# A change to a kernel

A Trainium2 kernel in raw Bass. Each change is traced through the code before it is run; then its result is given, and at the end why.

## The inputs

From the reference program:

~~~python
kernel_name = 'mk_xattn_ffn_d1_seqx_r4_ae4b90'
~~~

The reference program's inputs, by name, type and shape:

~~~text
x: float32 [4, 512, 512]
ctx_512: float32 [4, 512, 128]
L0_xattn_W0: float32 [8, 128, 64]
L0_xattn_a_self0: float32 [8, 64]
L0_xattn_a_neigh0: float32 [8, 64]
L0_xattn_b0: float32 [8, 64]
L0_xattn_W1: float32 [8, 512, 64]
L0_xattn_a_self1: float32 [8, 64]
L0_xattn_a_neigh1: float32 [8, 64]
L0_xattn_b1: float32 [8, 64]
L0_ffn_W1: float32 [2048, 512]
L0_ffn_W2: float32 [512, 2048]
~~~

## The kernel

This version passes the check below. Parts that the changes do not touch are left out, as marked.

~~~python
import concourse.bass as bass
from concourse import mybir
from contextlib import ExitStack
FP32 = mybir.dt.float32
FP16 = mybir.dt.float16
BF16 = mybir.dt.bfloat16
ALU = mybir.AluOpType
ACT = mybir.ActivationFunctionType
AX = mybir.AxisListType
P = 128
G, N, F_IN = 4, 512, 128
H, F_OUT = 8, 64
D = H * F_OUT
FF = 2048
RT = N // P
NT = G * RT
KD = D // P
KF = FF // P
FC = FF // D
HK = KF // 2
LRELU_ALPHA = 0.2
MASK_VAL = -10000000000.0
EPS = 1e-5
QMAX = 127.0
QMIN_SCALE = 1e-5
ROUND16 = 1536.0
class Chain:
    def __init__(self, eng, sem, base=0):
        self.eng, self.sem, self.base, self.n = eng, sem, base, 0
    def __call__(self, ins):
        self.add(ins)
        self.eng.wait_ge(self.sem, self.base + self.n)
    def add(self, ins):
        self.n += 1
        ins.then_inc(self.sem, 1)
def general_attention(nc, A, x2, ident, sb, pb, sem):
# ... lines 37 to 41 left out
    W = [sb("gp_gat_w0", [P, 1, D], FP32), sb("gp_gat_w1", [P, KD, D], FP32)]
# ... lines 43 to 64 left out
    t_dram = nc.dram_tensor("t_scratch", [H, N], FP32)
# ... lines 66 to 69 left out
    const_in, x_in, t_out, t_in = sem("g_const_in"), sem("g_x_in"), sem("g_t_out"), sem("g_t_in")
    chain, v_ready, var_ready, rstd_ready, mask_ready = (sem(s) for s in (
        "g_chain", "g_v_ready", "g_var_ready", "g_rstd_ready", "g_mask_ready"))
# ... lines 73 to 77 left out
    half_set = sem("g_half_set")
    KC = [1, KD]
    TPL = H * RT
    with nc.Block() as block:
        @block.sync
        def _(sp):
# ... lines 84 to 89 left out
            with sp.Fori(0, G) as g:
                sp.wait_ge(x2_ready, 1 + g)
                sp.dma_start(xg[:], x_v[bass.ds(g, 1)].rearrange("o p t d -> (o p) t d")).then_inc(x_in, 16)
                sp.dma_start(ctxT[:, 0, :], A["ctxT"][bass.ds(g, 1)].rearrange("o f n -> (o f) n")).then_inc(x_in, 16)
                for l in range(2):
                    sp.wait_ge(st_ready, 2 * g + l + 1)
# ... lines 96 to 98 left out
        @block.gpsimd
        def _(pool):
            nc.gpsimd.memset(half[:], -0.5).then_inc(half_set, 1)
            pool.wait_ge(half_set, 1)
            with pool.Fori(0, G) as g:
                pool.wait_ge(var_ready, g + 1)
                nc.gpsimd.tensor_tensor(rstd[:], tmp[:], half[:], ALU.pow).then_inc(rstd_ready, 1)
        @block.tensor
        def _(pe):
# ... lines 108 to 110 left out
            with pe.Fori(0, G) as g:
                pe.wait_ge(x_in, 32 * g + 32)
                for l in range(2):
                    XT = ctxT if l == 0 else hT
# ... lines 115 to 142 left out
                    with pe.Fori(0, H) as h:
                        pe.wait_ge(feat_ready, 12 * g + (RT if l == 0 else 3 * RT))
                        for t in range(RT):
                            k = t % 2
# ... lines 147 to 167 left out
        def _(act):
            act.sem_inc(p_ready, 1)
            act.sem_inc(pT_ready, 1)
            with act.Fori(0, G) as g:
                for l in range(2):
# ... lines 173 to 177 left out
                    for t in range(RT):
                        act.wait_ge(feat_mm, base + (0 if l == 0 else 2 * RT) + t + 1)
                        nc.scalar.copy(feat[:, t, :], psA[t % 2][:]).then_inc(feat_ready, 1)
                    with act.Fori(0, H) as h:
# ... lines 182 to 199 left out
        def _(dve):
# ... lines 201 to 215 left out
            with dve.Fori(0, G) as g:
                link = Chain(dve, chain, before + g * per_all)
                dve.wait_ge(x_in, 32 * g + 32)
                for t in range(RT):
                    link.add(nc.vector.bn_stats(st[:, t, :], xg[:, t, :]))
                dve.wait_ge(chain, link.base + link.n)
                link.add(nc.vector.memset(rest[:], 0.0))
                for t in range(RT):
                    link.add(nc.vector.bn_aggr(mv[:, t, :], st[:, t, :]))
                dve.wait_ge(chain, link.base + link.n)
                link(nc.vector.tensor_scalar(tmp[:], mv[:, :, 1], EPS, None, ALU.add))
                dve.sem_inc(var_ready, 1)
# ... lines 228 to 274 left out
def feed_forward(nc, A, x2, wq, wdeq, ident16, sb, pb, sem):
    w1q = wq[0][:].rearrange("p (c f) -> p c f", c=KD)
    w2q = wq[1][:].rearrange("p (c d) -> p c d", c=KF)
# ... lines 278 to 301 left out
    half_set, chain, xvar, xrstd, xq, xdq_ready = (sem(s) for s in (
        "f_half_set", "f_chain", "f_xvar", "f_xrstd", "f_xq", "f_xdq"))
# ... lines 304 to 306 left out
    with nc.Block() as block:
        @block.gpsimd
        def _(pool):
            nc.gpsimd.memset(nhalf[:], -0.5).then_inc(half_set, 1)
            pool.wait_ge(half_set, 1)
            with pool.Fori(0, G) as g:
                pool.wait_ge(xvar, g + 1)
                nc.gpsimd.tensor_tensor(xrs[:], xve[:], nhalf[:], ALU.pow).then_inc(xrstd, 1)
        @block.sync
        def _(sp):
            with sp.Fori(0, NT // 2) as k:
                for j in range(2):
                    sp.wait_ge(outr, 2 * k + j + 1)
                    sp.dma_start(out_v[:, bass.ds(2 * k + j, 1), :], res[:, j:j + 1, :]).then_inc(stored[j], 16)
            for j in range(2):
                sp.wait_ge(stored[j], 16 * (NT // 2))
        @block.tensor
        def _(pe):
            def transpose_x(g2, i2, n, first=False):
                pe.wait_ge(xq, g2 + 1)
                if not first:
                    pe.wait_ge(xqT_ready, n)
                for c in range(KD):
                    last = nc.tensor.transpose(ps_x[:, c * P:(c + 1) * P], q16_t(g2, i2)[:, c * P:(c + 1) * P], ident16[:])
                last.then_inc(xT, 1)
            def q16_t(g2, i2):
                k = g2 % 2 if isinstance(g2, int) else None
                if k is not None:
                    return q16[:, k, i2, :]
                return q16[:, bass.ds(g2 % 2, 1), i2, :].rearrange("p o d -> p (o d)")
            def hidden(n, j, first=False):
                pe.wait_ge(xqT_ready, n + 1)
                for c in range(FC):
                    if not (first and c < 2):
                        pe.wait_ge(silu, FC * n + c - 1)
                    for kc in range(KD):
                        last = nc.tensor.matmul(ps_1[c % 2][:], xqT[:, j, kc, :], w1q[:, kc, c * D:(c + 1) * D],
                                                start=(kc == 0), stop=(kc == KD - 1))
                    last.then_inc(f1, 1)
# ... lines 346 to 388 left out
        def _(act):
            def copy_xT(n, j, first=False):
                act.wait_ge(xT, n + 1)
                if not first:
                    act.wait_ge(f1, FC * (n - 1))
                nc.scalar.activation(xqT[:, j].rearrange("p c n -> p (c n)"), ps_x[:], ACT.Copy,
                                     bias=-ROUND16).then_inc(xqT_ready, 1)
            def silus(n, i, g, j, first=False):
                if i == 0:
                    act.wait_ge(xdq_ready, g + 1)
                if not first:
                    act.wait_ge(hq, n - 1)
                for c in range(FC):
                    act.wait_ge(f1, FC * n + c + 1)
                    nc.scalar.activation(hid[:, j, c * D:(c + 1) * D], ps_1[c % 2][:], ACT.Silu,
                                         scale=xdq[:, i:i + 1]).then_inc(silu, 1)
            def copy_hT(n, j):
                act.wait_ge(hT, 2 * n + 1)
                if not (isinstance(n, int) and n < 2):
                    act.wait_ge(f2, n - 1)
                nc.scalar.activation(hqT[:, j, 0:HK].rearrange("p c n -> p (c n)"), ps_h[0][:], ACT.Copy,
                                     bias=-ROUND16).then_inc(hqT_a, 1)
            copy_xT(0, 0, first=True)
            copy_xT(1, 1, first=True)
# ... lines 413 to 431 left out
        def _(dve):
            def dequant_x():
                nc.vector.tensor_scalar(xdq[:], xan[:], wdeq[:, 0:1], None, ALU.mult).then_inc(xdq_ready, 1)
            PER_X, PER_T = RT * 4 + 1 + 4, 4
            def prepare_x(g, link):
# ... lines 437 to 439 left out
                for t in range(RT):
                    link.add(nc.vector.bn_stats(xst[:, t, :], gx(t)))
                dve.wait_ge(chain, link.base + link.n)
                link.add(nc.vector.memset(rest[:], 0.0))
                for t in range(RT):
                    link.add(nc.vector.bn_aggr(xmv[:, t, :], xst[:, t, :]))
                dve.wait_ge(chain, link.base + link.n)
                for t in range(RT):
                    link.add(nc.vector.tensor_scalar(xc[:, t, :], gx(t), xmv[:, t, 0:1], None, ALU.subtract))
                dve.wait_ge(chain, link.base + link.n)
                for t in range(RT):
                    link.add(nc.vector.tensor_reduce(xam[:, t:t + 1], xc[:, t, :], AX.X, ALU.max,
                                                     apply_absolute_value=True))
                dve.wait_ge(chain, link.base + link.n)
                nc.vector.tensor_scalar(xve[:], xmv[:, :, 1], EPS, None, ALU.add).then_inc(xvar, 1)
                dve.wait_ge(xrstd, g + 1)
# ... lines 456 to 465 left out
                last.then_inc(xq, 1)
            def round_h(n, j, link, first=False):
                dve.wait_ge(silu, FC * (n + 1))
                link(nc.vector.tensor_reduce(ham[:, j, 0:1], hid[:, j, :], AX.X, ALU.max, apply_absolute_value=True))
                link(nc.vector.tensor_scalar(ham[:, j, 1:2], ham[:, j, 0:1], QMIN_SCALE, 1.0 / QMAX, ALU.max, ALU.mult))
                link(nc.vector.reciprocal(ham[:, j, 2:3], ham[:, j, 1:2]))
                link(nc.vector.tensor_scalar(ham[:, j, 3:4], ham[:, j, 1:2], wdeq[:, 1:2], None, ALU.mult))
                if not first:
                    dve.wait_ge(hT, 2 * (n - 1))
                nc.vector.tensor_scalar(h16[:, j, :], hid[:, j, :], ham[:, j, 2:3], ROUND16,
                                        ALU.mult, ALU.add).then_inc(hq, 1)
            def copy_hT(n, j, first=False):
                dve.wait_ge(hT, 2 * n + 2)
                if not first:
                    dve.wait_ge(f2, n - 1)
                nc.vector.tensor_scalar(hqT[:, j, HK:KF].rearrange("p c n -> p (c n)"), ps_h[1][:], -ROUND16, None,
                                        ALU.add).then_inc(hqT_b, 1)
            def result(n, j, first=False):
                dve.wait_ge(f2, n + 1)
                if not first:
                    dve.wait_ge(stored[j], 8 * (n - j))
                xv = x2[:, n, :] if isinstance(n, int) else x2[:, bass.ds(n, 1), :].rearrange("p o d -> p (o d)")
                nc.vector.scalar_tensor_tensor(out=res[:, j, :], in0=ps_2[:], scalar=ham[:, j, 3:4], in1=xv,
                                               op0=ALU.mult, op1=ALU.add).then_inc(outr, 1)
# ... lines 490 to 521 left out
def wait(eng, sem, value):
    if not isinstance(value, int) or value > 0:
        eng.wait_ge(sem, value)
def at(tensor, i):
    if isinstance(i, int):
        return tensor[:, i]
    return tensor[:, bass.ds(i, 1)].rearrange("p o d -> p (o d)")
def one_neighbour(nc, A, wq, wdeq, ident, ident16, verdict, sb, pb, sem):
    NS = 6
    PC = FF
    X = sb("x_all", [P, NT, D], FP32)
    raw = sb("w_raw", [P, NS, PC], FP32)
    slot = [[0, 1, 2, 3], [4, 5, 0, 1]]
    w16 = sb("w_rounded", [P, 2, PC], FP16)
    wsums = sb("w_sums", [P, 2, KD], FP32)
    wsum = sb("w_sum", [P, 2], FP32)
    wscale = sb("w_scale", [P, 2], FP32)
# ... lines 539 to 551 left out
    E = sb("elu_exp", [P, 2, D], FP32)
    hT = sb("hT", [P, KD, N], FP32)
    gb = sb("gat_out", [P, 2, D], FP32)
    junk = sb("squares", [P, D], FP32)
# ... lines 556 to 579 left out
    HA = 4 * H
# ... lines 581 to 583 left out
    NSQ = 11 + HA
# ... lines 585 to 587 left out
    small = sb("small", [1, 16], FP32)
    warm = sb("warm", [1, 2], FP32)
    bnd = sb("bound", [P, 1], FP32)
    rms = sb("rms", [P, NT], FP32)
    far = sb("far", [P, 2, NT], FP32)
    slack = sb("slack", [P, 1], FP32)
    a_rows = raw[0:HA, 4, 0:F_OUT]
    ps_x = pb("ps_x", [P, D], FP16)
    ps_1 = [pb(f"ps_1_{i}", [P, D], FP32) for i in range(2)]
    ps_h = [pb(f"ps_h_{i}", [P, HK * P], FP16) for i in range(2)]
    ps_2 = pb("ps_2", [P, D], FP32)
    ps_g = [pb(f"ps_g{i}", [P, D], FP32) for i in range(2)]
    idx_dram = nc.dram_tensor("idx_scratch", [NT * P, 1], mybir.dt.uint32)
    idx_v = idx_dram.ap().rearrange("(g p t) o -> p g (t o)", g=G, t=RT)
    ctx_rows = A["ctx"].rearrange("g n f -> (g n) f")
    x_v = A["x"].rearrange("g (p t) d -> p g (t d)", t=RT)
    out_v = A["out"].rearrange("g (p t) d -> p g (t d)", t=RT)
    ff_v = [A["ff1"].rearrange("(c p) f -> p c f", p=P), A["ff2"].rearrange("(c p) d -> p c d", p=P)]
    names = ("id_set ones_set sel_set half_set chain summed wtotal scaled rounded clipped wq_done idx_ready "
             "b1_ready yT_mm yT_cp h0_mm e0 h0_done g1_mm e1 g1_done sq_done x2_done xvar xrstd xq xdq_ready "
             "xT xqT_ready f1 silu hq hTt hqT_a hqT_b f2 outr asq_done norm_sq norm_ready n_mm pow_in pow_out "
             "c_ready warmed c_mm v_in v_mm verdict_ready pow2_in pow2_out").split()
    S = {n: sem("s_" + n) for n in names}
    (id_set, ones_set, sel_set, half_set, chain, summed, wtotal, scaled, rounded, clipped, wq_done, idx_ready,
     b1_ready, yT_mm, yT_cp, h0_mm, e0, h0_done, g1_mm, e1, g1_done, sq_done, x2_done, xvar, xrstd, xq, xdq_ready,
     xT, xqT_ready, f1, silu, hq, hTt, hqT_a, hqT_b, f2, outr, asq_done, norm_sq, norm_ready, n_mm, pow_in, pow_out,
     c_ready, warmed, c_mm, v_in, v_mm, verdict_ready, pow2_in, pow2_out) = (S[n] for n in names)
    x_in = [sem(f"s_x_in{g}") for g in range(G)]
    ff_in = [[sem(f"s_ff_in{i}_{c}") for c in range(KD)] for i in range(2)]
    w0_in, w1_in, b_in, ctx_in, row_in = (sem(f"s_{n}") for n in ("w0_in", "w1_in", "b_in", "ctx_in", "row_in"))
    idx_out, cg_in = [sem("s_idx_out0"), sem("s_idx_out")], sem("s_cg_in")
    idx2_in = [sem(f"s_idx2_in{t}") for t in range(RT)]
    stored = [sem(f"s_stored{i}") for i in range(2)]
    def store_places(eng, g):
        eng.dma_start(idx_v[:, g, :], idx[:, g * RT:(g + 1) * RT, :].rearrange("p t o -> p (t o)")).then_inc(idx_out[min(g, 1)], 16)
    def first_banks(g):
        if isinstance(g, int) and g == 0:
            return ps_1[0], [ps_g[1], ps_1[1], ps_g[0], ps_1[0]]
        return ps_g[0], [ps_g[1], ps_g[0], ps_g[1], ps_g[0]]
    with nc.Block() as block:
        @block.sync
        def _(sp):
            def load_x(g):
                sp.dma_start(X[:, g * RT:(g + 1) * RT, :].rearrange("p t d -> p (t d)"), x_v[:, g, :]).then_inc(x_in[g], 16)
            def load_piece(i, c):
                dst, src = raw[:, slot[i][c], :], ff_v[i]
                n = KD if i == 0 else KF
                src = src[:, c * n // KD:(c + 1) * n // KD, :].rearrange("p c f -> p (c f)") if i == 0 else \
                    src[:, c * n // KD:(c + 1) * n // KD, :]
                if i:
                    dst = dst.rearrange("p (c f) -> p c f", f=D)
                sp.dma_start(dst, src).then_inc(ff_in[i][c], 16)
# ... lines 640 to 643 left out
            load_piece(0, 0)
            sp.wait_ge(x_in[0], 16)
            load_piece(0, 1)
            sp.wait_ge(idx_out[0], 16)
# ... lines 648 to 657 left out
            for c in range(2, KD):
                sp.wait_ge(rounded, c - 1)
                sp.wait_ge(ff_in[1][c - 2], 16)
                load_piece(1, c)
# ... lines 662 to 664 left out
            load_x(3)
            sp.wait_ge(rounded, 3)
            sp.dma_start(raw[:, 2, :].rearrange("p (t f) -> p t f", f=F_IN),
                         A["ctx"].rearrange("g (t p) f -> p (g t) f", p=P)).then_inc(ctx_in, 16)
            sp.wait_ge(rounded, KD + 1)
            sp.dma_start(a_rows, A["a_rows"]).then_inc(row_in, 16)
            with sp.Fori(0, G) as g:
# ... lines 672 to 678 left out
        def _(pool):
            for n, i in enumerate((ident, ident16)):
                nc.gpsimd.memset(i[:], 0.0).then_inc(id_set, 1)
                pool.wait_ge(id_set, 2 * n + 1)
                nc.gpsimd.affine_select(out=i[:], in_=i[:], compare_op=ALU.not_equal, fill=1.0, base=0,
                                        pattern=[[-1, P]], channel_multiplier=1).then_inc(id_set, 1)
            nc.gpsimd.memset(nhalf[:], -0.5)
            nc.gpsimd.memset(warm[:], 0.0).then_inc(id_set, 1)
            nc.gpsimd.memset(phalf[:], 0.5).then_inc(half_set, 1)
            pool.wait_ge(half_set, 1)
            def second_places(g):
                if g:
                    pool.wait_ge(idx_ready, RT * (g + 1))
                    store_places(pool, g)
                    pool.wait_ge(idx_out[1], 16 * g)
                else:
                    pool.wait_ge(idx_out[0], 16)
                for t in range(RT):
                    n = RT * g + t
                    nc.gpsimd.indirect_dma_start(
                        out=idx2[:, n, :], out_offset=None, in_=idx_dram.ap(),
                        in_offset=bass.IndirectOffsetOnAxis(ap=idx[:, n, :], axis=0)).then_inc(idx2_in[t], 16)
            def gather(g):
                wait(pool, yT_mm, g)
                for t in range(RT):
                    pool.wait_ge(idx2_in[t], 16 * (g + 1))
                    nc.gpsimd.indirect_dma_start(
                        out=cg[:, t, :], out_offset=None, in_=ctx_rows,
                        in_offset=bass.IndirectOffsetOnAxis(ap=idx2[:, RT * g + t, :], axis=0)).then_inc(cg_in, 16)
            def add_x(n, j):
                pool.wait_ge(g1_done, n + 1)
                x = at(X, n)
                nc.gpsimd.tensor_tensor(x, x, gb[:, j, :], ALU.add).then_inc(x2_done, 1)
            def root(m):
                pool.wait_ge(xvar, m + 1)
                nc.gpsimd.tensor_tensor(xrs[:], xve[:], nhalf[:], ALU.pow).then_inc(xrstd, 1)
            second_places(0)
            gather(0)
            second_places(1)
            gather(1)
            for g in range(G):
                for t in range(RT):
                    if g and t == 2:
                        root(2 * g)
                        if g == 1:
                            second_places(2)
                    add_x(RT * g + t, t % 2)
                    if g == 0 and t == 2:
                        root(0)
                if g == 1:
                    gather(2)
                root(2 * g + 1)
                if g == 1:
                    second_places(3)
                    gather(3)
            pool.wait_ge(sq_done, NT)
            nc.gpsimd.tensor_scalar(rms[:], sumsq[:], 1.0 / N, EPS, ALU.mult, ALU.add).then_inc(pow2_in, 1)
            pool.wait_ge(pow2_in, 1)
            nc.gpsimd.tensor_tensor(rms[:], rms[:], phalf[:, 0:NT], ALU.pow).then_inc(pow2_out, 1)
            pool.wait_ge(pow_in, 1)
            nc.gpsimd.tensor_tensor(rt0[:], sq0[:], phalf[0:1, 0:NSQ], ALU.pow).then_inc(pow_out, 1)
        @block.tensor
        def _(pe):
            def weight_total(i):
                pe.wait_ge(summed, 2 * i + 2)
                nc.tensor.matmul(ps_2[:, i:i + 1], ones[:], wsum[:, i:i + 1], start=True, stop=True).then_inc(wtotal, 1)
            def gat_transpose(g):
                wait(pe, g1_done, RT * g)
                pe.wait_ge(cg_in, 16 * RT * (g + 1))
                for t in range(RT):
                    last = nc.tensor.transpose(first_banks(g)[0][:, t * P:(t + 1) * P], cg[:, t, :], ident[:])
                last.then_inc(yT_mm, 1)
            def gat_first(g, pieces=range(KD)):
                for c in pieces:
                    if c == 0:
                        pe.wait_ge(yT_cp, g + 1)
                    if c >= 2 and not (isinstance(g, int) and g == 0):
                        pe.wait_ge(h0_done, KD * g + c - 1)
                    nc.tensor.matmul(first_banks(g)[1][c][:], w0[:, c * P:(c + 1) * P], yT[:],
                                     start=True, stop=True).then_inc(h0_mm, 1)
            def gat_second(g, tiles):
                for t in tiles:
                    if t == 0:
                        pe.wait_ge(h0_done, KD * (g + 1))
                    if t >= 2:
                        pe.wait_ge(g1_done, RT * g + t - 1)
                    ps = ps_g[(t + 1) % 2]
                    nc.tensor.matmul(ps[:], sel[:], b1p[:], start=True, stop=False)
                    for c in range(KD):
                        last = nc.tensor.matmul(ps[:], hT[:, c, t * P:(t + 1) * P], w1[:, c, :],
                                                start=False, stop=(c == KD - 1))
                    last.then_inc(g1_mm, 1)
            def transpose_x(n, i):
                if i % 2 == 0:
                    pe.wait_ge(xq, n // 2 + 1 if isinstance(n, int) else (n - i) // 2 + i // 2 + 1)
                wait(pe, xqT_ready, n)
                for c in range(KD):
                    last = nc.tensor.transpose(ps_x[:, c * P:(c + 1) * P],
                                               q16[:, i // 2, i % 2, c * P:(c + 1) * P], ident16[:])
                last.then_inc(xT, 1)
            w1q = wq[0][:].rearrange("p (c f) -> p c f", c=KD)
            w2q = wq[1][:].rearrange("p (c d) -> p c d", c=KF)
            def hidden(n, j):
                pe.wait_ge(xqT_ready, n + 1)
                if isinstance(n, int) and n == 0:
                    pe.wait_ge(h0_done, KD)
                for c in range(FC):
                    wait(pe, silu, FC * n + c - 1)
                    for kc in range(KD):
                        last = nc.tensor.matmul(ps_1[c % 2][:], xqT[:, j, kc, :], w1q[:, kc, c * D:(c + 1) * D],
                                                start=(kc == 0), stop=(kc == KD - 1))
                    last.then_inc(f1, 1)
            def transpose_h(n, j):
                pe.wait_ge(hq, n + 1)
                for b, copied in enumerate((hqT_a, hqT_b)):
                    wait(pe, copied, n)
                    for c in range(HK):
                        k = b * HK + c
                        last = nc.tensor.transpose(ps_h[b][:, c * P:(c + 1) * P], h16[:, j, k * P:(k + 1) * P],
                                                   ident16[:])
                    last.then_inc(hTt, 1)
            def project(n, j, part):
                if part == 0:
                    wait(pe, outr, n)
                pe.wait_ge((hqT_a, hqT_b)[part], n + 1)
                for kc in range(part * HK, (part + 1) * HK):
                    last = nc.tensor.matmul(ps_2[:], hqT[:, j, kc, :], w2q[:, kc, :],
                                            start=(kc == 0), stop=(kc == KF - 1))
                if part == 1:
                    last.then_inc(f2, 1)
            def body(g, gat=True, final=False):
                for i in range(RT):
                    n = RT * g + i
                    transpose_h(n, i % 2)
                    if not (final and i == RT - 1):
                        hidden(n + 1, (i + 1) % 2)
                    if gat and i == 0:
                        gat_transpose(g + 1)
                        gat_first(g + 1, (0, 1))
                    if gat and i in (1, 2):
                        gat_second(g + 1, (2 * i - 2, 2 * i - 1))
                    if final and i == 2:
                        spread_bound()
                    project(n, i % 2, 0)
                    if final and i == RT - 1:
                        slack_row()
                    project(n, i % 2, 1)
                    if not (final and i >= 2):
                        transpose_x(n + 2, (i + 2) % RT)
                    if gat and i == 0:
                        gat_first(g + 1, (2, 3))
                    if final and i == 0:
                        norm_sums()
            def norm_sums():
                pe.wait_ge(norm_ready, 1)
                nc.tensor.matmul(ps_g[0][0:1, 0:10], ones[:, 0:1], norms[:, 1:11], start=True, stop=True)
                nc.tensor.transpose(ps_g[1][0:1, 0:P], norms[:, 0:1], ident[:])
                nc.tensor.transpose(ps_g[1][0:1, P:P + HA], asq[:], ident[0:HA, 0:HA]).then_inc(n_mm, 1)
            def spread_bound():
                pe.wait_ge(c_ready, 1)
                nc.tensor.matmul(ps_g[0][:, 16:17], ones[0:1, :], small[0:1, 8:9], start=True, stop=True).then_inc(c_mm, 1)
            def slack_row():
                pe.wait_ge(v_in, 1)
                nc.tensor.transpose(ps_g[1][0:1, 0:P], slack[:], ident[:]).then_inc(v_mm, 1)
            pe.wait_ge(id_set, 4)
            pe.wait_ge(ones_set, 1)
            pe.wait_ge(w0_in, 16)
            gat_transpose(0)
            gat_first(0)
            pe.wait_ge(w1_in, 16)
            pe.wait_ge(sel_set, 1)
            pe.wait_ge(b1_ready, 1)
            gat_second(0, (0,))
            weight_total(0)
            gat_second(0, (1, 2, 3))
            weight_total(1)
            transpose_x(0, 0)
            transpose_x(1, 1)
            pe.wait_ge(wq_done, KD)
            hidden(0, 0)
            pe.wait_ge(scaled, 2)
            body(0)
            with pe.Fori(1, G - 1) as g:
                body(g)
            body(G - 1, gat=False, final=True)
        @block.scalar
        def _(act):
            def sum_piece(i, c):
                act.wait_ge(ff_in[i][c], 16)
                wait(act, asq_done, KD * i + c)
                nc.scalar.activation(hid[:, 1, :], raw[:, slot[i][c], :], ACT.Abs,
                                     accum_out=wsums[:, i, c:c + 1]).then_inc(asq_done, 1)
            def round_piece(i, c):
                n = KD * i + c
                wait(act, wq_done, n - 1)
                nc.scalar.activation(w16[:, c % 2, :], raw[:, slot[i][c], :], ACT.Copy, scale=wscale[:, i:i + 1],
                                     bias=ROUND16).then_inc(rounded, 1)
            def copy_yT(g):
                act.wait_ge(yT_mm, g + 1)
                wait(act, h0_mm, KD * g)
                nc.scalar.copy(yT[:], first_banks(g)[0][:]).then_inc(yT_cp, 1)
            def gat_first(g, pieces=range(KD)):
                for c in pieces:
                    act.wait_ge(h0_mm, KD * g + c + 1)
                    if isinstance(g, int) and g == 0 and c >= 2:
                        act.wait_ge(h0_done, c - 1)
                    nc.scalar.activation(E[:, (c + 1) % 2, :], first_banks(g)[1][c][:], ACT.Exp,
                                         bias=b0T[:, c:c + 1]).then_inc(e0, 1)
            def warm_silu():
                nc.scalar.activation(warm[0:1, 1:2], warm[0:1, 0:1], ACT.Silu).then_inc(warmed, 1)
            def gat_second(g, tiles):
                for t in tiles:
                    act.wait_ge(g1_mm, RT * g + t + 1)
                    nc.scalar.activation(E[:, (t + 1) % 2, :], ps_g[(t + 1) % 2][:], ACT.Exp).then_inc(e1, 1)
            def squares(g, tiles=range(RT)):
                act.wait_ge(x_in[g], 16)
                for t in tiles:
                    n = RT * g + t
                    wait(act, sq_done, n)
                    nc.scalar.activation(junk[:], X[:, n, :], ACT.Square,
                                         accum_out=sumsq[:, n:n + 1]).then_inc(sq_done, 1)
            def copy_xT(n, j):
                act.wait_ge(xT, n + 1)
                wait(act, f1, FC * (n - 1))
                nc.scalar.activation(xqT[:, j].rearrange("p c n -> p (c n)"), ps_x[:], ACT.Copy,
                                     bias=-ROUND16).then_inc(xqT_ready, 1)
            def silus(n, i):
                if i % 2 == 0:
                    act.wait_ge(xdq_ready, (n - i) // 2 + i // 2 + 1)
                wait(act, hq, n - 1)
                for c in range(FC):
                    act.wait_ge(f1, FC * n + c + 1)
                    nc.scalar.activation(hid[:, i % 2, c * D:(c + 1) * D], ps_1[c % 2][:], ACT.Silu,
                                         scale=xdq[:, i // 2, i % 2:i % 2 + 1]).then_inc(silu, 1)
            def copy_hT(n, j):
                act.wait_ge(hTt, 2 * n + 1)
                wait(act, f2, n - 1)
                nc.scalar.activation(hqT[:, j, 0:HK].rearrange("p c n -> p (c n)"), ps_h[0][:], ACT.Copy,
                                     bias=-ROUND16).then_inc(hqT_a, 1)
            def body(g, gat=True, final=False, between=()):
                for i in range(RT):
                    n = RT * g + i
                    copy_hT(n, i % 2)
                    if not (final and i == RT - 1):
                        silus(n + 1, (i + 1) % RT)
                    if i < len(between):
                        between[i]()
                    if gat and i == 0:
                        copy_yT(g + 1)
                        gat_first(g + 1, (0, 1))
                    if gat and i in (1, 2):
                        gat_second(g + 1, (2 * i - 2, 2 * i - 1))
                    if gat and i > 0 and i < 3:
                        act.wait_ge(warmed, 3 * g + i + 1)
                        warm_silu()
                    if not (final and i >= 2):
                        copy_xT(n + 2, i % 2)
                    if gat and i == 0:
                        gat_first(g + 1, (2, 3))
                        act.wait_ge(warmed, 3 * g + i + 1)
                        warm_silu()
            def square(src, total):
                if len(src.shape) == 2:
                    out = junk[0:src.shape[0], 0:src.shape[1]]
                else:
                    out = junk[:, 0:src.shape[1] * src.shape[2]].rearrange("p (a b) -> p a b", b=src.shape[2])
                nc.scalar.activation(out, src, ACT.Square, accum_out=total).then_inc(norm_sq, 1)
            def square_ctx():
                act.wait_ge(ctx_in, 16)
                act.wait_ge(sq_done, 2 * RT)
                for n in range(NT):
                    wait(act, norm_sq, n)
                    square(raw[:, 2, n * F_IN:(n + 1) * F_IN], rown[:, n:n + 1])
            def square_weights():
                act.wait_ge(norm_sq, NT)
                square(w0[:], norms[:, 1:2])
                for h in range(H):
                    act.wait_ge(norm_sq, NT + 1 + h)
                    square(w1[:, :, h * F_OUT:(h + 1) * F_OUT], norms[:, 2 + h:3 + h])
                act.wait_ge(norm_sq, NT + 1 + H)
                square(b0T[:], norms[:, 10:11])
                act.wait_ge(row_in, 16)
                act.wait_ge(norm_sq, NT + 2 + H)
                square(a_rows, asq[:])
            def square_x():
                act.wait_ge(norm_sq, NT + 3 + H)
                squares(2)
                squares(3)
            act.wait_ge(id_set, 5)
            warm_silu()
            squares(0)
            act.wait_ge(idx_ready, RT)
            store_places(act, 0)
            for c in range(KD - 1):
                sum_piece(0, c)
            copy_yT(0)
            act.wait_ge(b_in, 32)
            gat_first(0)
            sum_piece(0, KD - 1)
            gat_second(0, (0,))
            act.wait_ge(scaled, 1)
            round_piece(0, 0)
            round_piece(0, 1)
            gat_second(0, (1,))
            round_piece(0, 2)
            round_piece(0, 3)
            gat_second(0, (2,))
            sum_piece(1, 0)
            sum_piece(1, 1)
            gat_second(0, (3,))
            sum_piece(1, 2)
            sum_piece(1, 3)
            copy_xT(0, 0)
            squares(1)
            copy_xT(1, 1)
            silus(0, 0)
            act.wait_ge(scaled, 2)
            for c in range(KD):
                round_piece(1, c)
            body(0, between=(lambda: None, square_ctx, square_weights, square_x))
            with act.Fori(1, G - 1) as g:
                body(g)
            body(G - 1, gat=False, final=True)
        @block.vector
        def _(dve):
            def index(n):
                link(nc.vector.max(top[:, n, :], X[:, n, :]))
                link(nc.vector.max_index(place[:, n % 2, :], top[:, n, :], X[:, n, :]))
                nc.vector.tensor_scalar(idx[:, n, :], place[:, n % 2, 0:1], float(N - 1), float(n // RT * N),
                                        ALU.min, ALU.add).then_inc(idx_ready, 1)
            def split_b1():
                dve.wait_ge(b_in, 32)
                link(nc.vector.memset(sel[:], 0.0))
                for k in range(3):
                    last = nc.vector.memset(sel[32 * k:32 * k + 1, :], 1.0)
                last.then_inc(sel_set, 1)
                link(nc.vector.tensor_copy(b1h[:, 0, :], b1[:]))
                link(nc.vector.tensor_tensor(b1r[:, 0, :], b1[:], b1h[:, 0, :], ALU.subtract))
                link(nc.vector.tensor_copy(b1h[:, 1, :], b1r[:, 0, :]))
                link(nc.vector.tensor_tensor(b1r[:, 1, :], b1r[:, 0, :], b1h[:, 1, :], ALU.subtract))
                link(nc.vector.tensor_copy(b1p[0:32, :], b1[0:32, :]))
                link(nc.vector.tensor_copy(b1p[32:64, :], b1r[32:64, 0, :]))
                nc.vector.tensor_copy(b1p[64:96, :], b1r[64:96, 1, :]).then_inc(b1_ready, 1)
            def weight_scale(i):
                dve.wait_ge(asq_done, KD * (i + 1))
                nc.vector.tensor_reduce(wsum[:, i:i + 1], wsums[:, i, :], AX.X, ALU.add).then_inc(summed, 2)
                dve.wait_ge(wtotal, i + 1)
                link(nc.vector.tensor_scalar(wdeq[:, i:i + 1], ps_2[:, i:i + 1], 1.0 / (D * FF), QMIN_SCALE,
                                             ALU.mult, ALU.max))
                nc.vector.reciprocal(wscale[:, i:i + 1], wdeq[:, i:i + 1]).then_inc(scaled, 1)
            def clip_piece(i, c):
                dve.wait_ge(rounded, KD * i + c + 1)
                link(nc.vector.tensor_scalar(w16[:, c % 2, :], w16[:, c % 2, :], ROUND16 - 1, ROUND16 + 1,
                                             ALU.max, ALU.min))
                nc.vector.tensor_scalar(wq[i][:, c * PC:(c + 1) * PC], w16[:, c % 2, :], -ROUND16, None,
                                        ALU.add).then_inc(wq_done, 1)
            def gat_first(g):
                for c in range(KD):
                    k = (c + 1) % 2
                    ps = first_banks(g)[1][c]
                    dve.wait_ge(e0, KD * g + c + 1)
                    link(nc.vector.tensor_scalar(E[:, k, :], E[:, k, :], 1.0, -1.0, ALU.min, ALU.add))
                    nc.vector.scalar_tensor_tensor(out=hT[:, c, :], in0=ps[:], scalar=b0T[:, c:c + 1],
                                                   in1=E[:, k, :], op0=ALU.add, op1=ALU.max).then_inc(h0_done, 1)
            def gat_second(g, tiles):
                for t in tiles:
                    n = RT * g + t
                    k = (t + 1) % 2
                    dve.wait_ge(e1, n + 1)
                    link(nc.vector.tensor_scalar(E[:, k, :], E[:, k, :], 1.0, -1.0, ALU.min, ALU.add))
                    wait(dve, x2_done, n - 1)
                    nc.vector.tensor_tensor(gb[:, t % 2, :], ps_g[k][:], E[:, k, :], ALU.max).then_inc(g1_done, 1)
            def statistics(g, q):
                dve.wait_ge(x2_done, RT * g + 2 * q + 2)
                for t in range(2):
                    link.add(nc.vector.bn_stats(xst[:, t, :], at(X, RT * g + 2 * q + t)))
                dve.wait_ge(chain, link.base + link.n)
                link.add(nc.vector.memset(rest[:], 0.0))
                for t in range(2):
                    link.add(nc.vector.bn_aggr(xmv[:, t, :], xst[:, t, :]))
                dve.wait_ge(chain, link.base + link.n)
                nc.vector.tensor_scalar(xve[:], xmv[:, :, 1], EPS, None, ALU.add).then_inc(xvar, 1)
                for t in range(2):
                    link.add(nc.vector.tensor_scalar(xc[:, t, :], at(X, RT * g + 2 * q + t), xmv[:, t, 0:1], None,
                                                     ALU.subtract))
                dve.wait_ge(chain, link.base + link.n)
                link(nc.vector.tensor_reduce(xam[:], xc[:], AX.X, ALU.max, apply_absolute_value=True))
            def round_x(g, q):
                dve.wait_ge(xrstd, 2 * g + q + 1)
                link(nc.vector.tensor_tensor(xan[:], xam[:], xrs[:], ALU.mult))
                link(nc.vector.tensor_scalar(xan[:], xan[:], QMIN_SCALE, 1.0 / QMAX, ALU.max, ALU.mult))
                link(nc.vector.reciprocal(xiv[:], xan[:]))
                link(nc.vector.tensor_tensor(xA[:], xiv[:], xrs[:], ALU.mult))
                wait(dve, silu, FC * (RT * (g - 1) + 2 * q + 2))
                nc.vector.tensor_scalar(xdq[:, q, :], xan[:], wdeq[:, 0:1], None, ALU.mult).then_inc(xdq_ready, 1)
                for t in range(2):
                    last = nc.vector.tensor_scalar(q16[:, q, t, :], xc[:, t, :], xA[:, t:t + 1], ROUND16,
                                                   ALU.mult, ALU.add)
                last.then_inc(xq, 1)
            def round_h(n, j):
                for c in range(FC):
                    dve.wait_ge(silu, FC * n + c + 1)
                    link.add(nc.vector.tensor_reduce(hmx[:, c:c + 1], hid[:, j, c * D:(c + 1) * D], AX.X, ALU.max,
                                                     apply_absolute_value=True))
                dve.wait_ge(chain, link.base + link.n)
                link(nc.vector.tensor_reduce(ham[:, j, 0:1], hmx[:], AX.X, ALU.max))
                link(nc.vector.tensor_scalar(ham[:, j, 1:2], ham[:, j, 0:1], QMIN_SCALE, 1.0 / QMAX, ALU.max, ALU.mult))
                link(nc.vector.reciprocal(ham[:, j, 2:3], ham[:, j, 1:2]))
                wait(dve, hTt, 2 * (n - 1))
                nc.vector.tensor_scalar(h16[:, j, :], hid[:, j, :], ham[:, j, 2:3], ROUND16,
                                        ALU.mult, ALU.add).then_inc(hq, 1)
            def copy_hT(n, j):
                dve.wait_ge(hTt, 2 * n + 2)
                wait(dve, f2, n - 1)
                nc.vector.tensor_scalar(hqT[:, j, HK:KF].rearrange("p c n -> p (c n)"), ps_h[1][:], -ROUND16, None,
                                        ALU.add).then_inc(hqT_b, 1)
            def result(n, j):
                link(nc.vector.tensor_scalar(ham[:, j, 3:4], ham[:, j, 1:2], wdeq[:, 1:2], None, ALU.mult))
                dve.wait_ge(f2, n + 1)
                wait(dve, stored[j], 8 * (n - j))
                nc.vector.scalar_tensor_tensor(out=res[:, j, :], in0=ps_2[:], scalar=ham[:, j, 3:4], in1=at(X, n),
                                               op0=ALU.mult, op1=ALU.add).then_inc(outr, 1)
            def body(g, gat=True, final=False, between=()):
                for i in range(RT):
                    n = RT * g + i
                    if not (isinstance(n, int) and n == 0):
                        result(n - 1, (i - 1) % 2)
                    copy_hT(n, i % 2)
                    if not (final and i == RT - 1):
                        round_h(n + 1, (i + 1) % 2)
                    if gat and i == 0:
                        gat_first(g + 1)
                    if gat and i in (1, 2):
                        gat_second(g + 1, (2 * i - 2, 2 * i - 1))
                    if gat and i in (1, 3):
                        statistics(g + 1, i // 2)
                        round_x(g + 1, i // 2)
                    if i < len(between):
                        between[i]()
            def norm_rows():
                dve.wait_ge(norm_sq, NT + 3 + H)
                nc.vector.tensor_reduce(norms[:, 0:1], rown[:], AX.X, ALU.max).then_inc(norm_ready, 1)
            def squared_norms():
                dve.wait_ge(n_mm, 1)
                link.add(nc.vector.tensor_reduce(sq0[:, 0:1], ps_g[1][0:1, 0:P], AX.X, ALU.max))
                link.add(nc.vector.tensor_copy(sq0[:, 1:2], ps_g[0][0:1, 9:10]))
                link.add(nc.vector.tensor_copy(sq0[:, 2:10], ps_g[0][0:1, 1:9]))
                link.add(nc.vector.tensor_copy(sq0[:, 10:11], ps_g[0][0:1, 0:1]))
                link(nc.vector.tensor_copy(sq0[:, 11:NSQ], ps_g[1][0:1, P:P + HA]))
                dve.sem_inc(pow_in, 1)
# ... lines 1129 to 1141 left out
            def row_slack():
                dve.wait_ge(c_mm, 1)
                dve.wait_ge(pow2_out, 1)
                link(nc.vector.tensor_scalar(bnd[:], ps_g[0][:, 16:17], 2.0 ** -18, None, ALU.add))
                link(nc.vector.tensor_scalar(far[:, 0, :], top[:, :, 0], -1.0, None, ALU.mult))
                link(nc.vector.tensor_tensor(far[:, 0, :], far[:, 0, :], top[:, :, 0], ALU.max))
                link(nc.vector.tensor_scalar(far[:, 0, :], far[:, 0, :], 2.0 ** -19, None, ALU.mult))
                link(nc.vector.scalar_tensor_tensor(out=far[:, 0, :], in0=rms[:], scalar=bnd[:], in1=far[:, 0, :],
                                                    op0=ALU.mult, op1=ALU.add))
                link(nc.vector.tensor_tensor(far[:, 1, :], top[:, :, 0], top[:, :, 1], ALU.subtract))
                link(nc.vector.tensor_tensor(far[:, 1, :], far[:, 1, :], far[:, 0, :], ALU.subtract))
                nc.vector.tensor_reduce(slack[:], far[:, 1, :], AX.X, ALU.min).then_inc(v_in, 1)
            link = Chain(dve, chain)
            link.add(nc.vector.memset(ones[:], 1.0))
            dve.wait_ge(chain, link.n)
            dve.sem_inc(ones_set, 1)
            dve.wait_ge(x_in[0], 16)
            for t in range(RT):
                index(t)
            split_b1()
            dve.wait_ge(x_in[1], 16)
            for t in range(RT):
                index(RT + t)
            dve.wait_ge(w0_in, 16)
            gat_first(0)
            weight_scale(0)
            gat_second(0, (0,))
            clip_piece(0, 0)
            clip_piece(0, 1)
            gat_second(0, (1,))
            clip_piece(0, 2)
            clip_piece(0, 3)
            gat_second(0, (2,))
            statistics(0, 0)
            gat_second(0, (3,))
            round_x(0, 0)
            statistics(0, 1)
            weight_scale(1)
            round_x(0, 1)
            round_h(0, 0)
            for c in range(KD):
                clip_piece(1, c)
            dve.wait_ge(x_in[2], 16)
            def index_rest(n):
                index(n)
                if n == 2 * RT + 2:
                    dve.wait_ge(x_in[3], 16)
                index(n + 1)
            body(0, between=[lambda t=t: index_rest(2 * (RT + t)) for t in range(RT)])
            norm_rows()
            base = link.n
            per_g = RT * (FC + 4) + KD + RT + 2 * (2 + 1 + 2 + 2 + 1) + 2 * 4
            with dve.Fori(1, G - 1) as g:
                link = Chain(dve, chain, base + (g - 1) * per_g)
                body(g)
                assert link.n == per_g, (link.n, per_g)
            link = Chain(dve, chain, base + (G - 2) * per_g)
            body(G - 1, gat=False, final=True, between=(squared_norms, bound, row_slack))
            dve.wait_ge(v_mm, 1)
            link(nc.vector.tensor_reduce(small[:, 9:10], ps_g[1][0:1, 0:P], AX.X, ALU.min))
            nc.vector.tensor_scalar(verdict[:], small[:, 9:10], 0.0, None, ALU.is_gt).then_inc(verdict_ready, 1)
            result(NT - 1, (NT - 1) % 2)
            dve.wait_ge(verdict_ready, 1)
def attention_and_feed_forward(nc, A):
    with ExitStack() as ctx:
        def scope(c):
            return (lambda n, s, d: c.enter_context(nc.sbuf_tensor(n, s, d)),
                    lambda n, s, d: c.enter_context(nc.psum_tensor(n, s, d)),
                    lambda n: c.enter_context(nc.semaphore(n)))
# ... lines 1211 to 1225 left out
def kernel(**inputs):
# ... lines 1227 to 1246 left out
    ap = {k: nc.dram_tensor(f"in_{k}", v.shape, mybir.dt.from_np(v.dtype), kind="ExternalInput").ap()
          for k, v in arrays.items()}
    out = nc.dram_tensor("out_0", (G, N, D), FP32, kind="ExternalOutput").ap()
    A = dict(ap, out=out, a=[[ap["as0"], ap["an0"]], [ap["as1"], ap["an1"]]], b=[ap["b0"], ap["b1"]])
# ... lines 1251 to 1254 left out
~~~

## The check

Each version is built for the chip and then run in the instruction-level simulator with its race detector on. The run must end, and the outputs must be finite and agree with the reference within bounds. A version can fail by a data race, a semaphore race, a deadlock, NaN or inf, wrong values, a read of memory that it has not written, or a refusal by the build. The simulator fills memory that was never written with NaN and refuses most reads of bytes that still belong to an earlier tile.

## Change 1, to the kernel above

~~~diff
--- before.py
+++ after.py
@@ -603,12 +603,12 @@
     x_v = A["x"].rearrange("g (p t) d -> p g (t d)", t=RT)
     out_v = A["out"].rearrange("g (p t) d -> p g (t d)", t=RT)
     ff_v = [A["ff1"].rearrange("(c p) f -> p c f", p=P), A["ff2"].rearrange("(c p) d -> p c d", p=P)]
-    names = ("id_set ones_set sel_set half_set chain summed wtotal scaled rounded clipped wq_done idx_ready "
+    names = ("id_set ones_set sel_set half_set chain summed wtotal scaled rounded pool_rounded wq_done idx_ready "
              "b1_ready yT_mm yT_cp h0_mm e0 h0_done g1_mm e1 g1_done sq_done x2_done xvar xrstd xq xdq_ready "
              "xT xqT_ready f1 silu hq hTt hqT_a hqT_b f2 outr asq_done norm_sq norm_ready n_mm pow_in pow_out "
              "c_ready warmed c_mm v_in v_mm verdict_ready pow2_in pow2_out").split()
     S = {n: sem("s_" + n) for n in names}
-    (id_set, ones_set, sel_set, half_set, chain, summed, wtotal, scaled, rounded, clipped, wq_done, idx_ready,
+    (id_set, ones_set, sel_set, half_set, chain, summed, wtotal, scaled, rounded, pool_rounded, wq_done, idx_ready,
      b1_ready, yT_mm, yT_cp, h0_mm, e0, h0_done, g1_mm, e1, g1_done, sq_done, x2_done, xvar, xrstd, xq, xdq_ready,
      xT, xqT_ready, f1, silu, hq, hTt, hqT_a, hqT_b, f2, outr, asq_done, norm_sq, norm_ready, n_mm, pow_in, pow_out,
      c_ready, warmed, c_mm, v_in, v_mm, verdict_ready, pow2_in, pow2_out) = (S[n] for n in names)
@@ -718,13 +718,17 @@
             gather(1)
             for g in range(G):
                 for t in range(RT):
-                    if g and t == 2:
+                    if t == 2:
                         root(2 * g)
                         if g == 1:
                             second_places(2)
                     add_x(RT * g + t, t % 2)
-                    if g == 0 and t == 2:
-                        root(0)
+                if g == 0:
+                    pool.wait_ge(scaled, 2)
+                    for c in (1, 3):
+                        pool.wait_ge(wq_done, KD + c - 1)
+                        nc.gpsimd.tensor_scalar(w16[:, 1, :], raw[:, slot[1][c], :], wscale[:, 1:2], ROUND16,
+                                                ALU.mult, ALU.add).then_inc(pool_rounded, 1)
                 if g == 1:
                     gather(2)
                 root(2 * g + 1)
@@ -851,9 +855,9 @@
             gat_second(0, (0,))
             weight_total(0)
             gat_second(0, (1, 2, 3))
-            weight_total(1)
             transpose_x(0, 0)
             transpose_x(1, 1)
+            weight_total(1)
             pe.wait_ge(wq_done, KD)
             hidden(0, 0)
             pe.wait_ge(scaled, 2)
@@ -974,7 +978,8 @@
             copy_yT(0)
             act.wait_ge(b_in, 32)
             gat_first(0)
-            sum_piece(0, KD - 1)
+            for n in range(KD - 1, KD + 2):
+                sum_piece(n // KD, n % KD)
             gat_second(0, (0,))
             act.wait_ge(scaled, 1)
             round_piece(0, 0)
@@ -983,18 +988,16 @@
             round_piece(0, 2)
             round_piece(0, 3)
             gat_second(0, (2,))
-            sum_piece(1, 0)
-            sum_piece(1, 1)
+            sum_piece(1, 2)
             gat_second(0, (3,))
-            sum_piece(1, 2)
             sum_piece(1, 3)
             copy_xT(0, 0)
-            squares(1)
             copy_xT(1, 1)
             silus(0, 0)
             act.wait_ge(scaled, 2)
-            for c in range(KD):
-                round_piece(1, c)
+            round_piece(1, 0)
+            squares(1)
+            round_piece(1, 2)
             body(0, between=(lambda: None, square_ctx, square_weights, square_x))
             with act.Fori(1, G - 1) as g:
                 body(g)
@@ -1027,7 +1030,10 @@
                                              ALU.mult, ALU.max))
                 nc.vector.reciprocal(wscale[:, i:i + 1], wdeq[:, i:i + 1]).then_inc(scaled, 1)
             def clip_piece(i, c):
-                dve.wait_ge(rounded, KD * i + c + 1)
+                if i and c % 2:
+                    dve.wait_ge(pool_rounded, c // 2 + 1)
+                else:
+                    dve.wait_ge(rounded, KD + c // 2 + 1 if i else c + 1)
                 link(nc.vector.tensor_scalar(w16[:, c % 2, :], w16[:, c % 2, :], ROUND16 - 1, ROUND16 + 1,
                                              ALU.max, ALU.min))
                 nc.vector.tensor_scalar(wq[i][:, c * PC:(c + 1) * PC], w16[:, c % 2, :], -ROUND16, None,
@@ -1170,17 +1176,18 @@
             clip_piece(0, 1)
             gat_second(0, (1,))
             clip_piece(0, 2)
+            statistics(0, 0)
             clip_piece(0, 3)
-            gat_second(0, (2,))
-            statistics(0, 0)
-            gat_second(0, (3,))
             round_x(0, 0)
+            weight_scale(1)
+            gat_second(0, (2, 3))
+            round_h(0, 0)
+            clip_piece(1, 0)
+            clip_piece(1, 1)
             statistics(0, 1)
-            weight_scale(1)
+            clip_piece(1, 2)
+            clip_piece(1, 3)
             round_x(0, 1)
-            round_h(0, 0)
-            for c in range(KD):
-                clip_piece(1, c)
             dve.wait_ge(x_in[2], 16)
             def index_rest(n):
                 index(n)
~~~

### Trace

1. The diff, hunk by hunk.
- Names: `clipped` becomes `pool_rounded`; the number of semaphores stays the same.
- Pool: `root(0)` moves ahead of `add_x(2)`. After the g=0 tiles, two `tensor_scalar` instructions write `w16[:, 1, :]` from raw slots 5 and 1.
- PE: `weight_total(1)` moves behind `transpose_x(0, 0)` and `transpose_x(1, 1)`.
- Act: `sum_piece(1, 0)` and `(1, 1)` move up and `sum_piece(1, 2)` moves ahead of `gat_second(0, (3,))`. `round_piece(1, 1)` and `(1, 3)` are dropped, and `squares(1)` sits between the two remaining round pieces.
- DVE `clip_piece`: odd pieces of i=1 wait on `pool_rounded`, even ones on `rounded` 5 and 6.
- DVE order: `statistics`, `round_x`, `weight_scale(1)`, `gat_second` and `round_h` are interleaved with the clips.

2. Can the moved `root(0)` hang? It waits `xvar` 1 from `statistics(0, 0)`, which waits `x2_done` 2. Pool gives that through `add_x(0)` and `add_x(1)`, which need `g1_done` 2. DVE has run `gat_second` for tiles 0 and 1 by then. `round_x(0, 0)` receives `xrstd` 1 without tile 2. It closes.

3. Can `weight_scale(1)` ahead of `gat_second(0, (2, 3))` hang? It waits `asq_done` 8, so Act must pass `gat_second(0, (3,))`, which waits `g1_mm` 4. PE tile 3 waits `g1_done` RT*0+3-1 = 2, already given. `sum_piece(1, 3)` needs its load, which SP issues after `rounded` 2 and `ff_in[1][1]`. DVE then waits `wtotal` 2. PE first runs `transpose_x(0, 0)` on `xq` 1 (`round_x(0, 0)` is earlier on DVE) and `transpose_x(1, 1)` on `xqT_ready` 1 (Act `copy_xT(0, 0)`). `weight_total(1)` waits `summed` 4, given before the `wtotal` wait. There is no cycle in the printed lines; some SP lines (648-657) are left out.

4. Do delayed tiles 2 and 3 lose their PSUM or `E` contents? Tile 2 uses `ps_g[1]` and `E[:, 1]`; tile 3 uses `ps_g[0]` and `E[:, 0]`. The next PE writer, `gat_transpose(1)`, waits `g1_done` 4. The next writer of `E` follows its matmuls. `ps_2` column 1 is written only after `summed` 4, later than DVE's read of column 0. It closes.

5. Is Pool's new instruction legal and fed? Its operands are all SBUF: fp32 raw, a [P,1] fp32 scale and an fp16 output. `scaled` 2 follows `asq_done` 8, so Act has seen all of `ff_in[1]`, and slots 5 and 1 have landed. `w16[:, 1, :]` was last used by `clip_piece(0, 3)`: for c=1 the wait is `wq_done` 4, and for c=3 it is 6, after `clip_piece(1, 1)`. The values are raw*scale+1536 rounded to fp16, the same arithmetic up to fp32 rounding.

6. Do Pool and DVE deadlock over the clips? DVE: `clip(1,0)` on `rounded` 5, `clip(1,1)` on `pool_rounded` 1, `statistics(0, 1)` on `x2_done` 4, `clip(1,2)` on `rounded` 6, `clip(1,3)` on `pool_rounded` 2, then `round_x(0, 1)` on `xrstd` 2. Pool: `add_x(3)`, piece 1, piece 3 on `wq_done` 6, then `root(1)` on `xvar` 2. All are met in order. Act's `round_piece(1, 2)` has n=6 and waits `wq_done` 5, which is `clip(1,0)`, the last user of `w16[:, 0]`. The counts agree.

7. Do users of `rounded` still fit a total of 6? The printed SP waits are 1, 2, 3 and KD+1 = 5. The 5 guards `a_rows` into slot 4, read last by `round_piece(1, 0)`, the fifth increment. Slot 2 is reused after 3. It closes.

8. Is `squares(1)` safe against Pool's `add_x(4)`? `square_ctx` makes Act wait `sq_done` 8 before Act's `gat_second(1, (0, 1))`; `e1`, then `g1_done`, lead to `add_x(4)`. It closes.

9. Who protects `wq[1]` when PE reads it? Each clip writes `wq[i][:, c * PC:(c + 1) * PC]` with PC = 2048; `w2q` rows hold D = 512, so a piece is four `kc`. `project(0, 0, 0)` reads kc 0..7, which is pieces 0 and 1, and so needs `wq_done` 6. PE has only `pe.wait_ge(wq_done, KD)`, which is 4; `project` waits `hqT_a` 1.

10. What did `hqT_a` 1 carry before? Act `copy_hT(0, 0)` followed `round_piece(1, 3)`, n=7, whose `wait(act, wq_done, n - 1)` was 6. That ordered pieces 0 and 1 before the matmuls. Now the last Act wait is `round_piece(1, 2)`: `wq_done` 5, piece 0 only. The wait for 6 moved to Pool, for c=3.

11. Does another path bring `wq_done` 6 to PE before that read? PE's earlier body(0) waits are:
- `hq` 1 from `round_h(0, 0)`, placed before every clip of i=1;
- `xqT_ready` 2, early;
- `silu` up to 6, from Act, which knows only 5;
- `g1_done` 4 and `cg_in` 128, both from before the clips or from gathers issued before Pool's new block;
- `yT_cp` 2, Act again, whose `copy_yT(1)` waits on PE counts only.

`scaled` 2 precedes the clips too. `outr` 0 is skipped by `wait`. `gat_first(1, (2, 3))`, with its `h0_done` waits, comes after `project`. No path exists from `clip_piece(1, 1)` to matmuls kc 4..7. The Trainium skill's overview says engines run in parallel and synchronize only through semaphores, so DVE's write and PE's read of that SBUF range are unordered.

12. Is part 1 affected as well? It waits `hqT_b` 1 from DVE `copy_hT(0, 0)`, which is behind `clip(1,3)` on the same queue; the PSUM page says the VectorE queue is strict FIFO, and `round_x(0, 1)` also runs between them with its chained waits. Only piece 1 is left open.

13. Weighing: the waits close without a hang, and the new Pool operands are ready. The missing order on `wq[1][:, 2048:4096]` holds on every schedule, even if timing usually has DVE finish first. A race detector should report it; if PE really came first it would read unwritten bytes, but the unordered pair is the root. The forecast is a data race between `clip_piece(1, 1)` and `project(0, 0, 0)`.

Verdict before the run: it fails with a data race (chance of passing: 8 in 100).

### Result

The version failed with a data race.

~~~text
RaceCondition: Single-core race (core 0)
READ(w2q) without proper synchronization with prior op WRITE(w2q) which is DVE instruction #94, but this READ is only synchronized with DVE instructions through #92.
Prior Instruction I-1967 : DVE TensorScalarPtr wait:S[s_chain]>=59 out=[dt.bfloat16@w2q_set+2048:[[8192, 128], [1, 2048]]] in=[dt.float16@w_rounded_set+2048:[[4096, 128], [1, 2048]], -1536] op0=AluOpType.add reverse0=False op1=AluOpType.bypass reverse1=False apply_transpose=False is_tensor_scalar_addr=False is_scalar_tensor_tensor=False is_tensor_tensor_scan=False negate_second_output=False  update:S[s_wq_done]++1
Current Instruction I-456 :  PE Matmult out=[dt.float32@ps_2_set:[[512, 128], [1, 512]]] in=[dt.bfloat16@w2q_set+2048:[[8192, 128], [1, 512]], dt.bfloat16@hqT_set+512:[[4096, 128], [1, 128]]] start_tensor_calc=False stop_tensor_calc=False tile_size=(128, 128) tile_position=(0, 0) 
~~~

## Trying a fix

Steps 9 to 11 found this fault. DVE #94 writes `w2q+2048`, so it is `clip_piece(1, 1)`, the sixth `wq_done`; the PE read starts at `hqT+512`, kc 4 of `project(0, 0, 0)`. PE reaches only #92, the end of `clip_piece(1, 0)`. PE itself needs `wq_done` `KD + 2`.

~~~diff
--- before.py
+++ after.py
@@ -804,4 +804,6 @@
             def project(n, j, part):
                 if part == 0:
+                    if isinstance(n, int) and n == 0:
+                        pe.wait_ge(wq_done, KD + 2)
                     wait(pe, outr, n)
                 pe.wait_ge((hqT_a, hqT_b)[part], n + 1)
~~~

The sixth `wq_done` belongs to piece 1, so kc 0 to 7 become ordered before the first projection; later tiles inherit it, and part 1 keeps `hqT_b`. The wait should not hang: both clips need `rounded` 5, `pool_rounded` 1 and `silu` 4, all given by work that PE has already fed. The remaining risk is a hidden race in the reordering, or an SP wait on `rounded` in left-out lines. Neither shows in printed lines. Chance of passing: 88 in 100.

The patched version passed the check.

The run confirms that the sixth `wq_done` was the missing order, and the waits do not hang in the simulator; the patched version was not run on a chip. The patch cures the fault and keeps the change's split between Pool and Act. It gives up one overlap: kc 0..3, which read piece 0, now also wait for piece 1. Part 1 still rests on `hqT_b`, and passed so.

## Why change 1 failed

Before the change, Act's `round_piece(1, 3)` ran `wait(act, wq_done, n - 1)` with n = 7, that is 6, ahead of `copy_hT(0, 0)`; so `hqT_a` 1 carried pieces 0 and 1 to PE.

The rule is in the Trainium skill's architecture overview: unsynchronized access to the same memory is a real hazard. A chip is exposed too: if PE came first, it would multiply whatever bytes that part of `wq[1]` held before the clip wrote it (not run).

The trace in hindsight. The forecast of a data race was right. Steps 9 to 11 decided it, and they hold: the piece-to-`kc` count, `wq_done` 6 lost with `round_piece(1, 3)`, and the list of PE waits that carry at most 5. Step 12's claim that only piece 1 stays open is supported by the patched version, which adds order only up to `clip_piece(1, 1)` and passes. Step 3 noted left-out SP lines; the verdict did not rest on them. The patched version keeps Pool's rounding of pieces 1 and 3, so that part passed the check along with the rest, though no run tested it alone.

To carry over. When work moves from one engine to another, list each wait that leaves with it and check whether a later increment on the old engine was carrying that wait to a third engine, here `hqT_a` carrying `wq_done` 6 to PE.
